# A change to a kernel

A Trainium2 kernel in raw Bass. Each change is traced through the code before it is run; then its result is given, and at the end why.

## The inputs

From the reference program:

~~~python
kernel_name = 'mk_adaln_d1_jaxref_r2_28e614'
~~~

The reference program's inputs, by name, type and shape:

~~~text
L0_attn_u: float32 [4, 1024, 2048]
L0_attn_Lambda_ri: float32 [64, 2]
L0_attn_p_ri: float32 [64, 2]
L0_attn_q_ri: float32 [64, 2]
L0_attn_Vc_ri: float32 [64, 64, 2]
L0_attn_Ct_ri: float32 [1, 64, 2]
L0_attn_Bp: float32 [64, 1]
L0_attn_D: float32 [1]
L0_attn_log_step: float32 [1]
L0_ffn_W: float32 [2048, 2048]
L0_ffn_bias: float32 [2048]
L0_ffn_A: float32 [16, 16, 2048]
L0_ffn_Bf: float32 [16, 2048, 16]
L0_ffn_coeffs: float32 [16]
L0_ffn_scales: float32 [16]
L0_c: float32 [4, 2048]
L0_wmod: float32 [2048, 12288]
~~~

## The kernel

This version passes the check below. Parts that the changes do not touch are left out, as marked.

~~~python
import math
from contextlib import ExitStack
import numpy as np
import concourse.bass as bass
from concourse import mybir
F32 = mybir.dt.float32
F32R = mybir.dt.float32r
ALU = mybir.AluOpType
ACT = mybir.ActivationFunctionType
AX = mybir.AxisListType
P = 128
D = 2048
ROWS = 4096
BATCH = 4
NB = D // P
G = 512
NG = ROWS // G
GPB = NG // BATCH
N_STATE = 64
NMOD = 6
SA, CA, GA, SB, CB, GB, GBIAS = range(NMOD + 1)
# ... lines 22 to 24 left out
ROUND = 1.5 * 2.0 ** 23
CONV_BANKS = 5
BANKS = 8
NE = 16 * 16
ER = NE // P
HALF = D // 2
HB = HALF // P
def semaphores(nc, ctx, names):
    return {n: ctx.enter_context(nc.semaphore(n)) for n in names.split()}
def scalar_of(t, b, c):
# ... lines 35 to 44 stand in the diff
    step((0, 0, 0))
    over_later_groups(eng, step)
def over_later_groups(eng, step):
    with eng.Fori(0, (NG - 2) // 2) as i:
        step((2 * i + 1, 1, i))
        step((2 * i + 2, 0, i + 1))
    step((NG - 1, 1, BATCH - 1))
def following(group):
    g, par, b = group
    if isinstance(g, int):
        return (g + 1, 1 - par, (g + 1) // GPB)
    return (g + 1, 1 - par, b + 1 if par == 1 else b)
def is_first(group):
    return isinstance(group[0], int) and group[0] == 0
def is_last(group):
    return isinstance(group[0], int) and group[0] == NG - 1
# ... lines 61 to 65 left out
SLICES = 4
SLICE = NB // SLICES
# ... lines 68 to 77 left out
KB = 1024
KH = D // 2
def w1_slot(n):
    slot = n % (W1_RING if n < NW1 // 2 else W1_SHORT)
# ... lines 82 to 84 left out
def phase_a(nc, io, keep):
    modT, S_hi, S_lo, ones, epsc = keep["modT"], keep["S_hi"], keep["S_lo"], keep["ones"], keep["eps"]
    with ExitStack() as ctx:
        sb = lambda n, s, d=F32: ctx.enter_context(nc.sbuf_tensor(n, s, d))
        base = nc.sbuf_base
        sb("a_slab", [P, 168 * KB // 4])
        at = lambda n, kib, s, d=F32: nc.alloc_sbuf_tensor_at(n, s, d, offset=base + int(kib * KB))
        X = [at(f"a_x{n}", 32 * n, [P, NB, G]) for n in range(2)]
        H = at("a_h", 64, [P, NB, G])
        h_hi = at("a_h_hi", 96, [P, NB, G], F32R)
        h_lo = at("a_h_lo", 128, [P, NB, G], F32R)
# ... lines 96 to 117 left out
        V = at("k_V", 138.875, [P, 2, 8])
# ... lines 119 to 129 left out
        stat = sb("a_stat", [P, 2, G])
        now = sb("a_now", [P, 2, NB])
# ... lines 132 to 136 left out
        bias = sb("m_bias", [P, NB])
        g1, g2 = (t[:].rearrange("p n b -> p (n b)").rearrange("p (b n) -> p b n", b=BATCH) for t in (ct, ce))
        conv = ctx.enter_context(nc.psum_tensor("a_conv", [P, CONV_BANKS, G], F32))
        mean = ctx.enter_context(nc.psum_tensor("a_mean", [P, G], F32))
        var = ctx.enter_context(nc.psum_tensor("a_var", [P, G], F32))
        mod = ctx.enter_context(nc.psum_tensor("m_mod", [P, SW], F32))
        s = semaphores(nc, ctx, "k_in k_b_ps k_chain k_sq_rdy k_sq2_rdy k_den k_R_rdy "
# ... lines 144 to 152 left out
        x_in = [semaphores(nc, ctx, " ".join(f"a_x_in{n}{c}" for c in range(NC))) for n in range(2)]
        x_in = [list(d.values()) for d in x_in]
        w1_in = list(semaphores(nc, ctx, " ".join(f"m_w1_in{n}" for n in range(W1_RING))).values())
        w2_in = list(semaphores(nc, ctx, " ".join(f"m_w2_in{n}" for n in range(W2_RING))).values())
        block = ctx.enter_context(nc.Block())
# ... lines 158 to 160 left out
        def _(sp):
            def load(group, c):
                g, par, _ = group
                sp.dma_start(X[par][:, c * CB4:(c + 1) * CB4, :],
                             of_group(io["x"], g, c * CB4, CB4)).then_inc(x_in[par][c], 16)
            def store(group, c):
                g, par, _ = group
                sp.wait_ge(s["a_x2_rdy"], NB * g + (c + 1) * CB4)
                sp.dma_start(of_group(io["x2"], g, c * CB4, CB4),
                             X[par][:, c * CB4:(c + 1) * CB4, :]).then_inc(s["a_x2_out"], 16)
            def store_stat(g):
                sp.wait_ge(s["a_stat_rdy"], g + 1)
                sp.dma_start(of_group(io["stat"], g, 0, 2), stat[:]).then_inc(s["a_stat_out"], 16)
            def tiles1(r):
                for k in range(NB):
                    n = NB * r + k
                    slot, _ = w1_slot(n)
                    if n >= W1_RING:
                        sp.wait_ge(s["m_w_used"], max(o for o in range(n) if w1_slot(o)[0] == slot) + 1)
                    for m in range(3):
                        sp.dma_start(w1[slot][m][:], io["wmod1"][m, r, k]).then_inc(w1_in[slot], 16)
            def tiles2(g, ks):
                for k in ks:
                    sp.wait_ge(s["m_w_used"], NW1 + NB * (g - 1) + max(k + 1 - W2_RING, 0))
# ... lines 185 to 187 left out
            def step(group):
                g = group[0]
                tiles = not is_last(group)
                if tiles:
                    tiles2(g, range(0, 4))
                store(group, 0)
                for c in range(NC):
                    if tiles:
                        tiles2(g, [4 + c])
                    if not is_last(group):
                        if c == 0:
                            sp.wait_ge(s["a_x2_out"], 16 * NC * g + 16)
                            sp.wait_ge(s["a_sum2"], (NB - 1) * (g - 1) + NB - 1)
                        sp.wait_ge(s["a_dev2"], NP2 * (g - 1) + 2 * (c + 1))
                        load(following(group), c)
                store(group, 1)
                store_stat(g - 1)
                if tiles:
                    tiles2(g, range(8, 13))
                store(group, 2)
                if tiles:
                    tiles2(g, range(13, NB))
                store(group, 3)
            first = (0, 0, 0)
            for dst, src in ((ct[:], io["cT"]), (ident[:], io["ident"]), (bias[:], io["biasT"]),
                             (ones[:], io["ones"]), (epsc[:], io["eps"])):
                sp.dma_start(dst, src).then_inc(s["m_in"], 16)
# ... lines 215 to 232 left out
        def _(pe):
            mm = nc.tensor.matmul
# ... lines 235 to 238 left out
            def cauchy_sums():
                pe.wait_ge(s["k_R_rdy"], 1)
                for h in range(2):
                    part = slice(64 * h, 64 * h + 64)
                    for j in range(NB):
                        out = conv[part, 4, 8 + 8 * j:16 + 8 * j]
                        mm(out, kt[4][part, j:KH:NB], V[part, 0, :], start=True, stop=False)
                        last = mm(out, kt[5][part, j:KH:NB], V[part, 1, :], start=False, stop=True)
# ... lines 247 to 256 left out
            def flip_strip():
                pe.wait_ge(s["k_strip_in"], 16)
                for n in range(4):
                    last = mm(conv[:, n, :], flip[:], strip[:, n * G:(n + 1) * G], start=True, stop=True)
                last.then_inc(s["k_strip_ps"], 1)
            def tile1(r, k):
# ... lines 263 to 265 left out
                slot, fills = w1_slot(n)
                pe.wait_ge(w1_in[slot], 48 * fills)
                for m in range(3):
                    last = mm(mod[32 * m:32 * m + BATCH, :], sl[:, k, :], w1[slot][m][:],
# ... lines 270 to 316 left out
            def step(group):
                g = group[0]
                for u, (j, a) in enumerate(UNITS):
                    if u == AT_MEAN2:
                        mean2(g - 1)
                    if u == AT_VAR2:
                        var2(g - 1)
                    if not is_last(group):
                        if u in AT_TILE:
                            tile2(g, AT_TILE.index(u))
                        if u == AT_MEAN1:
                            mean1(g + 1)
                        if u == AT_VAR1:
                            var1(g + 1)
                        if u == AT_TURN:
                            turn(SLICES + g, TURNS)
                    unit(g, j, a)
# ... lines 334 to 376 left out
        def _(dve):
# ... lines 378 to 472 left out
            def collect(rounds, used, n, cols):
                dve.wait_ge(s["m_w_used"], used)
                for m in range(n):
                    last = v.tensor_copy(rows[32 * m:32 * m + BATCH, 0:cols], mod[32 * m:32 * m + BATCH, 0:cols])
                last.then_inc(s["m_rows_rdy"], 1)
            def gate(dst, n):
                a, b = g1[:, :, 0:n], g2[:, :, 0:n]
                mlink = lambda ins: link(ins, "m_chain")
                v.tensor_scalar(a, dst, 0.0, 2.0, ALU.is_ge, mul)
                mlink(v.tensor_scalar(b, dst, -1.0, None, mul))
                v.tensor_scalar(a, a, -1.0, None, add)
                mlink(v.tensor_tensor(b, b, dst, ALU.max))
                mlink(v.tensor_scalar(b, b, 0.25, None, ALU.max))
                mlink(v.tensor_tensor(dst, a, b, mul))
            def slice_scalars(r):
                dve.wait_ge(s["m_turned"], r + 1)
                src = mod[:].rearrange("p (n q c) -> p n q c", n=SLICE, q=4)
                for m in range(3):
                    c0 = m * NB + r * SLICE
                    last = v.tensor_copy(modT[:, :, c0:c0 + SLICE], src[:, :, m, 0:BATCH].rearrange("p n b -> p b n"))
                last.then_inc(s["m_spread"], 1)
                dve.wait_ge(s["m_spread"], r + 1)
                comp = lambda m: modT[:, :, m * NB + r * SLICE:m * NB + (r + 1) * SLICE]
                v.tensor_scalar(comp(CA), comp(CA), 1.0, None, add).then_inc(s["m_slice_rdy"], 1)
                gate(comp(GA), SLICE)
            def sixth_scalars(group):
# ... lines 499 to 502 left out
                for n in range(TURNS):
                    dst = modT[:, :, bass.DynSlice((3 + i) * NB + (0 if par == 1 else NB // 2) + n, 4, TURNS)]
                    last = v.tensor_scalar(dst, src[:, n, :, 0:BATCH].rearrange("p q b -> p b q"), 1.0, None, mul)
                last.then_inc(s["m_spread"], 1)
            def finish_scalars():
                dve.wait_ge(s["m_spread"], SLICES + 6)
                comp = lambda m: modT[:, :, m * NB:(m + 1) * NB]
# ... lines 510 to 516 left out
            def epilogue(group, *js):
                g, par, b = group
                for j in js:
                    dve.wait_ge(s["a_conv_rdy"], NB * g + j + 1)
                    x = X[par][:, j, :]
                    v.scalar_tensor_tensor(x, conv[:, j % CONV_BANKS, :], scalar_of(modT, b, GA * NB + j), x,
                                           mul, add).then_inc(s["a_x2_rdy"], 1)
            def add_squares(g, n, rdy, chain):
                dve.wait_ge(rdy, NP2 * g + n + 1)
                t = sq[:, n % 2]
                if n == 0:
                    v.tensor_tensor(sqa[:], t[:, 0, :], t[:, 1, :], add).then_inc(chain, 1)
                    return
                base = (NB - 1) * g + 2 * n - 1
                dve.wait_ge(chain, base)
                v.tensor_tensor(sqa[:], sqa[:], t[:, 0, :], add).then_inc(chain, 1)
                dve.wait_ge(chain, base + 1)
                v.tensor_tensor(sqa[:], sqa[:], t[:, 1, :], add).then_inc(chain, 1)
            def variance2(group, ns):
                g, par, _ = group
# ... lines 537 to 549 left out
            def variance1(group, ns):
                g, par, _ = group
# ... lines 552 to 561 left out
            def finish2(g):
# ... lines 563 to 566 left out
                v.reciprocal(stat[:, 1, :], sqa[:]).then_inc(s["a_stat_rdy"], 1)
# ... lines 568 to 575 left out
            def step(group):
# ... lines 577 to 579 left out
                last = is_last(group)
# ... lines 581 to 621 left out
            first = (0, 0, 0)
# ... lines 623 to 650 left out
        def _(pool):
            v = nc.gpsimd
            def sum1(group, loads):
                g, par, _ = group
                if not is_first(group):
                    pool.wait_ge(s["a_mean1"], g)
                for n in range(1, NB):
                    if n == 1 or n % CB4 == 0:
                        pool.wait_ge(x_in[par][n // CB4], 16 * loads)
                    if n == 1:
                        v.tensor_tensor(acc1[:], X[par][:, 0, :], X[par][:, 1, :], ALU.add).then_inc(s["a_sum1"], 1)
                    else:
                        pool.wait_ge(s["a_sum1"], (NB - 1) * g + n - 1)
                        v.tensor_tensor(acc1[:], acc1[:], X[par][:, n, :], ALU.add).then_inc(s["a_sum1"], 1)
            def sum2(group, *js):
                g, par, _ = group
                for j in js:
                    pool.wait_ge(s["a_x2_rdy"], NB * g + j + 1)
                    if j == 0:
                        continue
                    if j == 1:
                        if not is_first(group):
                            pool.wait_ge(s["a_mean2"], g)
                        v.tensor_tensor(acc2[:], X[par][:, 0, :], X[par][:, 1, :], ALU.add).then_inc(s["a_sum2"], 1)
                    else:
                        pool.wait_ge(s["a_sum2"], (NB - 1) * g + j - 1)
                        v.tensor_tensor(acc2[:], acc2[:], X[par][:, j, :], ALU.add).then_inc(s["a_sum2"], 1)
            def low(g, blocks):
                for a in blocks:
                    pool.wait_ge(s["a_hi_rdy"], NB * g + a + 1)
                    v.tensor_tensor(h_lo[:, a, :], H[:, a, :], h_hi[:, a, :], ALU.subtract
                                    ).then_inc(s["a_lo_rdy"], 1)
            def step(group):
                g, par, b = group
                sum2(group, *range(0, 6))
                if not is_last(group):
                    sum1(following(group), b + 2 if par == 1 else b + 1)
                sum2(group, *range(6, NB - 1))
                if not is_last(group):
                    low(g + 1, range(0, 8))
                sum2(group, NB - 1)
                if not is_last(group):
                    low(g + 1, range(8, NB))
            first = (0, 0, 0)
# ... lines 695 to 704 stand in the diff
            low(1, range(8, NB))
            over_later_groups(pool, step)
        @block.scalar
        def _(act):
            def squares1(g, ns=range(NP2)):
                for n in ns:
                    act.wait_ge(s["a_dev1"], NP2 * g + n + 1)
                    if n >= 2:
                        act.wait_ge(s["a_sqa1"], (NB - 1) * g + 2 * (n - 2) + 1)
                    nc.scalar.activation(sq[:, n % 2], H[:, 2 * n:2 * n + 2, :], ACT.Square).then_inc(s["a_sq1_rdy"], 1)
# ... lines 715 to 718 left out
            def sigma(var_rdy, g, done):
                act.wait_ge(var_rdy, g + 1)
                nc.scalar.activation(sqa[:], var[:], ACT.Sqrt, bias=epsc[:, 0:1]).then_inc(done, 1)
            def high(g, a):
                act.wait_ge(s["a_h_rdy"], NB * g + a + 1)
                if not (isinstance(g, int) and g == 0):
                    if a < NB - 1:
                        act.wait_ge(s["a_hl_free"], (NB - 1) * (g - 1) + a + 1)
                    else:
                        act.wait_ge(s["a_conv_rdy"], NB * g)
                nc.scalar.activation(h_hi[:, a, :], H[:, a, :], ACT.Copy).then_inc(s["a_hi_rdy"], 1)
            def split(g, blocks, t):
                for n, a in enumerate(blocks):
                    act.wait_ge(s["a_u1"], NP2 * g + a // 2 + 1)
                    nc.scalar.activation(H[:, a, :], H[:, a, :], ACT.Identity, scale=t[:, CA * NB + a:CA * NB + a + 1],
                                         bias=t[:, SA * NB + a:SA * NB + a + 1]).then_inc(s["a_h_rdy"], 1)
                    if n:
                        high(g, a - 1)
# ... lines 737 to 743 stand in the diff
                g = group[0]
                squares1(g)
                sigma(s["a_var1"], g, s["a_sd1"])
                current(group)
                split(g, range(NB), now[:].rearrange("p m c -> p (m c)"))
            def step(group):
                g = group[0]
                squares2(g - 1)
                sigma(s["a_var2"], g - 1, s["a_sd2"])
                if not is_last(group):
                    prepare(following(group))
            for dst, src in ((scal[:, 0:1], io["log_step"].to_broadcast([P, 1])), (st[:], io["state"]),
                             (trig[0:64], io["trig"][0].partition_broadcast(64)),
                             (trig[64:128], io["trig"][1].partition_broadcast(64)),
                             (vc[:], io["vcT"]), (bp[:], io["bp"]), (cospj[:], io["cos_pj"]), (idft[:], io["idft"]),
# ... lines 759 to 761 left out
            nc.scalar.activation(ce[:], ct[:], ACT.Exp, scale=-1.0).then_inc(s["m_exp"], 1)
            act.wait_ge(s["k_zero_rdy"], 1)
            act.dma_start(io["kpad"][0:P].rearrange("(a b) -> a b", a=1), zero[:]).then_inc(s["k_out"], 16)
            act.wait_ge(s["k_in"], 16 * NK_IN)
            nc.scalar.activation(kt[2][:], trig[:, 0, :], ACT.Square, scale=st[:, 0:1]).then_inc(s["k_sq_rdy"], 1)
# ... lines 767 to 770 left out
            act.dma_start(io["kpad"][P:P + D].rearrange("(a b) -> a b", a=NB), KT[:]).then_inc(s["k_out"], 16)
            squares1(0, range(2, 4))
            act.wait_ge(s["k_out"], 32)
            src = io["kpad"][1:P + D]
            toeplitz = bass.AP(tensor=src.tensor, offset=src.offset, ap=[[1, P], [1, D]])
# ... lines 776 to 778 left out
            nc.scalar.activation(S_hi[:], conv[:, 0:4, :].rearrange("p b r -> p (b r)"), ACT.Copy).then_inc(s["k_hi"], 1)
            sigma(s["a_var1"], 0, s["a_sd1"])
            act.wait_ge(s["k_S_rdy"], 1)
            for r in range(SLICES):
                act.wait_ge(s["m_slice_rdy"], r + 1)
                if r == SLICES - 1:
                    act.wait_ge(s["m_w_used"], NW1)
                split(0, range(SLICE * r, SLICE * (r + 1)), modT[:, 0, :])
            prepare((1, 1, 0))
# ... lines 788 to 977 stand in the diff
                elif k < HL_RING - 1 and not is_first(group):
                    act.wait_ge(S["hl_free"], (NB - 1) * (g - 1) + NB + k - HL_RING + 1)
# ... lines 980 to 1038 stand in the diff
                        if k == NB - 1:
# ... lines 1040 to 1046 stand in the diff
        keep = {
            "modT": sb(top, "modT", [P, BATCH, (NMOD + 1) * NB]),
            "ones": sb(top, "ones", [P, P]),
            "eps": sb(top, "eps", [P, 1]),
        }
        with ExitStack() as conv:
            keep["S_hi"] = sb(conv, "S_hi", [P, D], F32R)
            keep["S_lo"] = sb(conv, "S_lo", [P, D], F32R)
            phase_a(nc, io, keep)
# ... lines 1056 to 1064 stand in the diff
    trig = np.stack([np.cos(theta), np.sin(theta)])
    trig[0, D // 2] = 0.0
    p, j, t1 = np.arange(P), np.arange(NB), np.arange(NB)
    t2 = np.arange(P)
    a = 2 * np.pi * np.outer(p, t2) / P + np.pi * p[:, None] / P
    u = (2 * np.pi * j[None, None, :] * t2[:, None, None] / D + np.pi * j[None, None, :] / D
         + 2 * np.pi * j[None, None, :] * t1[None, :, None] / NB)
    unroll = np.stack([np.cos(u), -np.sin(u)], axis=-1) / D
    return {
        "trig": trig.reshape(2, 2, D // 2).transpose(1, 0, 2),
# ... lines 1075 to 1082 left out
def kernel(**inputs):
    import concourse.bacc as bacc
    from concourse.bass_utils import run_bass_kernel_spmd
    A = {k.removeprefix("L0_"): np.asarray(v) for k, v in inputs.items()}
# ... lines 1087 to 1109 left out
    io = {n: nc.dram_tensor(f"in_{n}", a.shape, F32, kind="ExternalInput").ap() for n, a in arrays.items()}
    io["out"] = nc.dram_tensor("out", (NG, P, NB, G), F32, kind="ExternalOutput").ap()
    io["x2"] = nc.dram_tensor("x2_scratch", (NG, P, NB, G), F32).ap()
    io["stat"] = nc.dram_tensor("stat_scratch", (NG, P, 2, G), F32).ap()
    io["kpad"] = nc.dram_tensor("k_scratch", (P + D,), F32).ap()
# ... lines 1115 to 1118 left out
~~~

## The check

Each version is built for the chip and then run in the instruction-level simulator with its race detector on. The run must end, and the outputs must be finite and agree with the reference within bounds. A version can fail by a data race, a semaphore race, a deadlock, NaN or inf, wrong values, a read of memory that it has not written, or a refusal by the build. The simulator fills memory that was never written with NaN and refuses most reads of bytes that still belong to an earlier tile. The race detector takes semaphore waits and drains, with what follows from them, as order. Queue order serves between TensorE's matmuls and transposes, except in the row-tile case below; on another engine it does not order a compute instruction's write after an earlier compute instruction's read, whatever the distance. It also counts as data races, when nothing orders them, two engines on one PSUM bank and 32-partition quadrant, reads included; two matmuls from different row tiles of one tiling mode into one bank and quadrant; and two Pool instructions in which different Q7 cores both read or both write the same 16 partitions, the cores being counted from each operand's start partition. A wait on an engine's compute instruction covers its earlier compute instructions. Most reads of SBUF or PSUM bytes last written under another tensor's name are refused, padding included.

## Change 1, to the kernel above

~~~diff
--- before.py
+++ after.py
@@ -35,10 +35,10 @@
     if isinstance(b, int):
         return t[:, b, c:c + 1]
     return t[:, bass.ds(b, 1), c:c + 1].rearrange("p b c -> p (b c)")
-def entry_of(t, b, n):
+def entry_of(t, b, c, n):
     if isinstance(b, int):
-        return t[:, b, 0:n]
-    return t[:, bass.ds(b, 1), 0:n].rearrange("p b c -> p (b c)")
+        return t[:, b, c:c + n]
+    return t[:, bass.ds(b, 1), c:c + n].rearrange("p b c -> p (b c)")
 def of_group(t, g, b0, n):
     return t[bass.ds(g, 1), :, b0:b0 + n, :].rearrange("g p b r -> (g p) b r")
 def over_groups(eng, step):
@@ -695,10 +695,10 @@
             sum1(first, 1)
             for r in range(SLICES):
                 low(0, range(SLICE * r, SLICE * (r + 1)))
-                if r < SLICES - 1:
-                    sum2(first, *range(SLICE * r, SLICE * (r + 1)))
                 if r == SLICES - 2:
                     sum1(following(first), 1)
+                if r > 0:
+                    sum2(first, *range(SLICE * (r - 1), SLICE * r))
             sum2(first, 12, 13, 14)
             low(1, range(0, 8))
             sum2(first, 15)
@@ -737,7 +737,7 @@
                 high(g, blocks[-1])
             def current(group):
                 g, _, b = group
-                nc.scalar.activation(now[:].rearrange("p m c -> p (m c)"), entry_of(modT, b, 2 * NB), ACT.Copy
+                nc.scalar.activation(now[:].rearrange("p m c -> p (m c)"), entry_of(modT, b, 0, 2 * NB), ACT.Copy
                                      ).then_inc(s["a_now_rdy"], 1)
                 act.wait_ge(s["a_now_rdy"], g)
             def prepare(group):
@@ -788,190 +788,219 @@
             over_later_groups(act, step)
             squares2(NG - 1)
             sigma(s["a_var2"], NG - 1, s["a_sd2"])
-def phase_f(nc, io, keep, half):
-    W_hi, W_lo = keep["W_hi"], keep["W_lo"]
-    NT = NB * 2
-    RING = 4
+NT = NB * 2
+NH = NB // 2
+T_RING, HL_RING, O_RING = 4, 4, 4
+A_RING = 4
+PART = 4
+AHEAD = 3
+AT_FIRST = NT - 6
+AT_LOAD = 5
+def phases_f_b(nc, io, keep):
+    modT, W_hi, W_lo = keep["modT"], keep["W_hi"], keep["W_lo"]
     with ExitStack() as ctx:
-        nm = lambda n: f"f{half}_{n}"
-        sb = lambda n, s, d=F32: ctx.enter_context(nc.sbuf_tensor(nm(n), s, d))
-        wsc = sb("wsc", [P, 2, ER])
-        ws = sb("ws", [P, ER])
-        bf = sb("bf", [P, ER, HALF])
-        bf_hi = sb("bf_hi", [P, ER, HALF], F32R)
-        bf_lo = sb("bf_lo", [P, ER, HALF], F32R)
-        A = sb("A", [P, NB, ER, P])
-        A_hi = sb("A_hi", [P, 2, ER, P], F32R)
-        A_lo = sb("A_lo", [P, 2, ER, P], F32R)
-        W = sb("W", [P, RING, G])
-        ps = ctx.enter_context(nc.psum_tensor(nm("ps"), [P, BANKS, G], F32))
-        sems = {n: ctx.enter_context(nc.semaphore(nm(n))) for n in
-                "in A_in ws_rdy bf_sc bf_hi_rdy bf_lo_rdy A_hi_rdy A_lo_rdy ps_rdy sum_rdy hi_rdy lo_rdy".split()}
-        W_in = [ctx.enter_context(nc.semaphore(nm(f"W_in{n}"))) for n in range(RING)]
+        sb = lambda n, s, d=F32: ctx.enter_context(nc.sbuf_tensor(n, s, d))
+        base = nc.sbuf_base
+        sb("l_slab", [P, 76 * KB // 4])
+        at = lambda n, kib, s, d=F32: nc.alloc_sbuf_tensor_at(n, s, d, offset=base + int(kib * KB))
+        X2 = at("b_x2", 0, [P, NB, G])
+        T = at("b_t", 32, [P, T_RING, G])
+        h_hi = at("b_hi", 40, [P, HL_RING, G], F32R)
+        h_lo = at("b_lo", 48, [P, HL_RING, G], F32R)
+        stat = at("b_stat", 56, [P, GPB, 2, G])
+        O = at("b_o", 64, [P, O_RING, G])
+        bf_hi = [at(f"f{h}_bf_hi", 16 * (1 - h), [P, ER, HALF], F32R) for h in range(2)]
+        bf_lo = [at(f"f{h}_bf_lo", 16 * (1 - h) + 8, [P, ER, HALF], F32R) for h in range(2)]
+        bf = at("f_bf", 56, [P, HALF])
+        A_hi = at("f_A_hi", 60, [P, 2, ER, P], F32R)
+        A_lo = at("f_A_lo", 62, [P, 2, ER, P], F32R)
+        W = at("f_W", 64, [P, O_RING, G])
+        A = at("f_A", 72, [P, A_RING, ER, P])
+        now = sb("b_now", [P, GPB, (NMOD + 1 - SB) * NB])
+        wsc = sb("f_wsc", [P, 2, ER])
+        ws = sb("f_ws", [P, ER])
+        ps = ctx.enter_context(nc.psum_tensor("l_ps", [P, BANKS, G], F32))
+        def by_half(letter, names):
+            return [{n: ctx.enter_context(nc.semaphore(f"{letter}{h}_{n}")) for n in names.split()} for h in range(2)]
+        FS = by_half("f", "bf_in bf_sc bf_hi_rdy bf_lo_rdy A_hi_rdy A_lo_rdy ps_rdy sum_rdy hi_rdy lo_rdy "
+                          + " ".join(f"W_in{n} A_in{n}" for n in range(O_RING)))
+        BS = by_half("b", "now_rdy early_in late_in dev u h_rdy hi_rdy lo_rdy hl_free ps_rdy gated out_rdy "
+                          + " ".join(f"stored{n}" for n in range(O_RING))
+                          + " " + " ".join(f"stat_in{n}" for n in range(GPB)))
+        wsc_in = ctx.enter_context(nc.semaphore("f_wsc_in"))
+        ws_rdy = ctx.enter_context(nc.semaphore("f_ws_rdy"))
         block = ctx.enter_context(nc.Block())
+        feature = lambda half, k: (HB * (1 - half) + k) % NB
+        place = lambda half, k: (NH * half + k) % NB
+        FIRST = (0, 0, 0)
         @block.sync
         def _(sp):
-            sp.dma_start(wsc[:], io["wsc"]).then_inc(sems["in"], 16)
-            sp.dma_start(bf[:], io["bf"][half]).then_inc(sems["in"], 16)
-            sp.dma_start(A[:], io["A"]).then_inc(sems["A_in"], 16)
-            for n in range(NT):
-                d, c = divmod(n, 2)
-                if n >= RING:
-                    sp.wait_ge(sems["hi_rdy"], n - RING + 1)
-                    sp.wait_ge(sems["lo_rdy"], n - RING + 1)
-                sp.dma_start(W[:, n % RING, :], io["W"][half, d, :, c * G:(c + 1) * G]).then_inc(W_in[n % RING], 16)
-        @block.tensor
-        def _(pe):
-            pe.wait_ge(sems["bf_hi_rdy"], 1)
-            pe.wait_ge(sems["bf_lo_rdy"], 1)
-            for n in range(NT):
-                d, c = divmod(n, 2)
-                if c == 0:
-                    pe.wait_ge(sems["A_hi_rdy"], d + 1)
-                    pe.wait_ge(sems["A_lo_rdy"], d + 1)
-                if n >= BANKS:
-                    pe.wait_ge(sems["sum_rdy"], n - BANKS + 1)
-                out = ps[:, n % BANKS, :]
+            def load(half, group, k0, sem):
+                for k in range(k0, k0 + NH, PART):
+                    sp.dma_start(X2[:, place(half, k):place(half, k) + PART, :],
+                                 of_group(io["x2"], group[0], feature(half, k), PART)).then_inc(sem, 16)
+            def load_early(half, group):
+                g, par, _ = group
+                sp.dma_start(stat[:, par], of_group(io["stat"], g, 0, 2)).then_inc(BS[half][f"stat_in{par}"], 16)
+                load(half, group, 0, BS[half]["early_in"])
+            def load_A(half, d):
+                S = FS[half]
+                if d >= A_RING:
+                    sp.wait_ge(S["A_hi_rdy"], d - A_RING + 1)
+                    sp.wait_ge(S["A_lo_rdy"], d - A_RING + 1)
+                sp.dma_start(A[:, d % A_RING], io["A"][:, d]).then_inc(S[f"A_in{d % A_RING}"], 16)
+            def fold_inputs(half):
+                S = FS[half]
+                for d in range(A_RING):
+                    load_A(half, d)
                 for e in range(ER):
-                    cols = slice(c * G, (c + 1) * G)
-                    nc.tensor.matmul(out, A_hi[:, d % 2, e, :], bf_hi[:, e, cols], start=(e == 0), stop=False)
-                    nc.tensor.matmul(out, A_hi[:, d % 2, e, :], bf_lo[:, e, cols], start=False, stop=False)
-                    mm = nc.tensor.matmul(out, A_lo[:, d % 2, e, :], bf_hi[:, e, cols], start=False,
-                                          stop=(e == ER - 1))
-                mm.then_inc(sems["ps_rdy"], 1)
+                    if e == 0 and half > 0:
+                        sp.wait_ge(BS[half - 1]["u"], NB * (NG - 1))
+                    if e > 0:
+                        sp.wait_ge(S["bf_lo_rdy"], e)
+                    sp.dma_start(bf[:], io["bf"][half, :, e, :]).then_inc(S["bf_in"], 16)
+            def fold(half):
+                S = FS[half]
+                for d in range(NB):
+                    if d >= A_RING:
+                        load_A(half, d)
+                    if d == AT_LOAD:
+                        sp.wait_ge(S["bf_lo_rdy"], ER)
+                        if half > 0:
+                            sp.wait_ge(BS[half - 1]["out_rdy"], HB * NG)
+                        load_early(half, FIRST)
+                    for c in range(2):
+                        n = 2 * d + c
+                        slot = n % O_RING
+                        if n >= O_RING:
+                            sp.wait_ge(S["hi_rdy"], n - O_RING + 1)
+                            sp.wait_ge(S["lo_rdy"], n - O_RING + 1)
+                        elif half > 0:
+                            sp.wait_ge(BS[half - 1][f"stored{slot}"], 16 * NG * (HB // O_RING))
+                        sp.dma_start(W[:, slot, :], io["W"][half, d, :, c * G:(c + 1) * G]
+                                     ).then_inc(S[f"W_in{slot}"], 16)
+                sp.wait_ge(S["ps_rdy"], NT)
+                load(half, FIRST, NH, BS[half]["late_in"])
+            def step(half, group):
+                g, S = group[0], BS[half]
+                if not is_last(group):
+                    sp.wait_ge(S["dev"], NB * g + NH)
+                    load_early(half, following(group))
+                elif half == 0:
+                    fold_inputs(1)
+                for o in range(HB):
+                    sp.wait_ge(S["out_rdy"], HB * g + o + 1)
+                    sp.dma_start(of_group(io["out"], g, half * HB + o, 1), O[:, o % O_RING:o % O_RING + 1, :]
+                                 ).then_inc(S[f"stored{o % O_RING}"], 16)
+                if not is_last(group):
+                    load(half, following(group), NH, S["late_in"])
+            sp.dma_start(wsc[:], io["wsc"]).then_inc(wsc_in, 16)
+            fold_inputs(0)
+            for half in range(2):
+                fold(half)
+                over_groups(sp, lambda group: step(half, group))
+            for half in range(2):
+                for n in range(O_RING):
+                    sp.wait_ge(BS[half][f"stored{n}"], 16 * NG * (HB // O_RING))
         @block.vector
         def _(dve):
             v = nc.vector
-            dve.wait_ge(sems["in"], 32)
-            v.tensor_tensor(ws[:], wsc[:, 0, :], wsc[:, 1, :], ALU.mult).then_inc(sems["ws_rdy"], 1)
-            dve.wait_ge(sems["ws_rdy"], 1)
-            for e in range(ER):
-                v.tensor_scalar(bf[:, e, :], bf[:, e, :], ws[:, e:e + 1], None, ALU.mult).then_inc(sems["bf_sc"], 1)
-            dve.wait_ge(sems["bf_hi_rdy"], 1)
-            v.tensor_tensor(bf_lo[:], bf[:], bf_hi[:], ALU.subtract).then_inc(sems["bf_lo_rdy"], 1)
-            def a_low(d):
-                dve.wait_ge(sems["A_hi_rdy"], d + 1)
-                v.tensor_tensor(A_lo[:, d % 2], A[:, d], A_hi[:, d % 2], ALU.subtract).then_inc(sems["A_lo_rdy"], 1)
-            a_low(0)
-            a_low(1)
-            for n in range(NT):
-                d, c = divmod(n, 2)
-                dve.wait_ge(sems["ps_rdy"], n + 1)
-                dve.wait_ge(W_in[n % RING], 16 * (n // RING + 1))
-                v.tensor_tensor(W[:, n % RING, :], W[:, n % RING, :], ps[:, n % BANKS, :],
-                                ALU.add).then_inc(sems["sum_rdy"], 1)
-                if c == 1 and d + 2 < NB:
-                    a_low(d + 2)
-        @block.scalar
-        def _(act):
-            act.wait_ge(sems["bf_sc"], ER)
-            nc.scalar.activation(bf_hi[:], bf[:], ACT.Copy).then_inc(sems["bf_hi_rdy"], 1)
-            act.wait_ge(sems["A_in"], 16)
-            def a_high(d):
-                if d >= 2:
-                    act.wait_ge(sems["ps_rdy"], 2 * (d - 1))
-                nc.scalar.activation(A_hi[:, d % 2], A[:, d], ACT.Copy).then_inc(sems["A_hi_rdy"], 1)
-            a_high(0)
-            a_high(1)
-            for n in range(NT):
-                d, c = divmod(n, 2)
-                if c == 0 and d >= 1 and d + 1 < NB:
-                    a_high(d + 1)
-                act.wait_ge(sems["sum_rdy"], n + 1)
-                nc.scalar.activation(W_hi[:, d, c * G:(c + 1) * G], W[:, n % RING, :], ACT.Copy
-                                     ).then_inc(sems["hi_rdy"], 1)
-        @block.gpsimd
-        def _(pool):
-            for n in range(NT):
-                d, c = divmod(n, 2)
-                cols = slice(c * G, (c + 1) * G)
-                pool.wait_ge(sems["hi_rdy"], n + 1)
-                nc.gpsimd.tensor_tensor(W_lo[:, d, cols], W[:, n % RING, :], W_hi[:, d, cols],
-                                        ALU.subtract).then_inc(sems["lo_rdy"], 1)
-def phase_b(nc, io, keep, half):
-    modT, W_hi, W_lo = keep["modT"], keep["W_hi"], keep["W_lo"]
-    order = [(HB * (1 - half) + n) % NB for n in range(NB)]
-    T_RING, HL_RING, O_RING = 4, 4, 4
-    NH = NB // 2
-    PART = 4
-    AHEAD = 3
-    with ExitStack() as ctx:
-        nm = lambda n: f"b{half}_{n}"
-        sb = lambda n, s, d=F32: ctx.enter_context(nc.sbuf_tensor(nm(n), s, d))
-        X2 = sb("x2", [P, NB, G])
-        T = sb("t", [P, T_RING, G])
-        h_hi = sb("hi", [P, HL_RING, G], F32R)
-        h_lo = sb("lo", [P, HL_RING, G], F32R)
-        stat = sb("stat", [P, GPB, 2, G])
-        O = sb("o", [P, O_RING, G])
-        now = sb("now", [P, GPB, (NMOD + 1) * NB])
-        ps = ctx.enter_context(nc.psum_tensor(nm("ps"), [P, BANKS, G], F32))
-        S = {n: ctx.enter_context(nc.semaphore(nm(n))) for n in
-             "now_rdy early_in late_in dev u h_rdy hi_rdy lo_rdy hl_free ps_rdy gated out_rdy".split()}
-        stat_in = [ctx.enter_context(nc.semaphore(nm(f"stat_in{n}"))) for n in range(GPB)]
-        stored = [ctx.enter_context(nc.semaphore(nm(f"stored{n}"))) for n in range(O_RING)]
-        block = ctx.enter_context(nc.Block())
-        @block.sync
-        def _(sp):
-            def load(group, k0, sem):
-                for k in range(k0, k0 + NH, PART):
-                    sp.dma_start(X2[:, k:k + PART, :], of_group(io["x2"], group[0], order[k], PART)
-                                 ).then_inc(sem, 16)
-            def load_early(group):
-                g, par, _ = group
-                sp.dma_start(stat[:, par], of_group(io["stat"], g, 0, 2)).then_inc(stat_in[par], 16)
-                load(group, 0, S["early_in"])
-            def step(group):
-                g = group[0]
-                if not is_last(group):
-                    sp.wait_ge(S["dev"], NB * g + NH)
-                    load_early(following(group))
-                for o in range(HB):
-                    sp.wait_ge(S["out_rdy"], HB * g + o + 1)
-                    sp.dma_start(of_group(io["out"], g, half * HB + o, 1), O[:, o % O_RING:o % O_RING + 1, :]
-                                 ).then_inc(stored[o % O_RING], 16)
-                if not is_last(group):
-                    load(following(group), NH, S["late_in"])
-            load_early((0, 0, 0))
-            load((0, 0, 0), NH, S["late_in"])
-            over_groups(sp, step)
-            for n in range(O_RING):
-                sp.wait_ge(stored[n], 16 * NG * (HB // O_RING))
-        @block.vector
-        def _(dve):
-            v = nc.vector
-            def step(group):
+            def a_low(half, d):
+                S = FS[half]
+                dve.wait_ge(S["A_hi_rdy"], d + 1)
+                v.tensor_tensor(A_lo[:, d % 2], A[:, d % A_RING], A_hi[:, d % 2], ALU.subtract
+                                ).then_inc(S["A_lo_rdy"], 1)
+            def fold(half):
+                S = FS[half]
+                for e in range(ER):
+                    dve.wait_ge(S["bf_in"], 16 * (e + 1))
+                    v.tensor_scalar(bf[:], bf[:], ws[:, e:e + 1], None, ALU.mult).then_inc(S["bf_sc"], 1)
+                    dve.wait_ge(S["bf_hi_rdy"], e + 1)
+                    v.tensor_tensor(bf_lo[half][:, e, :], bf[:], bf_hi[half][:, e, :], ALU.subtract
+                                    ).then_inc(S["bf_lo_rdy"], 1)
+                if half > 0:
+                    dve.wait_ge(BS[half - 1]["u"], NB * NG)
+                a_low(half, 0)
+                a_low(half, 1)
+                for n in range(NT):
+                    d, c = divmod(n, 2)
+                    if n == AT_FIRST:
+                        normalize(half, FIRST, range(AHEAD))
+                    dve.wait_ge(S["ps_rdy"], n + 1)
+                    dve.wait_ge(S[f"W_in{n % O_RING}"], 16 * (n // O_RING + 1))
+                    v.tensor_tensor(W[:, n % O_RING, :], W[:, n % O_RING, :], ps[:, n % BANKS, :],
+                                    ALU.add).then_inc(S["sum_rdy"], 1)
+                    if c == 1 and d + 2 < NB:
+                        a_low(half, d + 2)
+            def normalize(half, group, ks):
                 g, par, b = group
+                S = BS[half]
                 loads = g // GPB + 1 if isinstance(g, int) else (b + 1)
-                for k in range(NB):
+                for k in ks:
                     n = NB * g + k
                     if k == 0:
-                        dve.wait_ge(stat_in[par], 16 * loads)
+                        dve.wait_ge(S[f"stat_in{par}"], 16 * loads)
                         dve.wait_ge(S["early_in"], 32 * (g + 1))
+                        if is_first(group) and half > 0:
+                            dve.wait_ge(BS[half - 1]["lo_rdy"], NB * NG)
                     if k == NH:
                         dve.wait_ge(S["late_in"], 32 * (g + 1))
                     if not (is_first(group) and k < T_RING):
                         dve.wait_ge(S["lo_rdy"], n - T_RING + 1)
                     t = T[:, k % T_RING, :]
-                    v.tensor_tensor(t, X2[:, k, :], stat[:, par, 0, :], ALU.subtract).then_inc(S["dev"], 1)
+                    v.tensor_tensor(t, X2[:, place(half, k), :], stat[:, par, 0, :], ALU.subtract).then_inc(S["dev"], 1)
                     dve.wait_ge(S["dev"], n + 1)
                     v.tensor_tensor(t, t, stat[:, par, 1, :], ALU.mult).then_inc(S["u"], 1)
-            over_groups(dve, step)
+            dve.wait_ge(wsc_in, 16)
+            v.tensor_tensor(ws[:], wsc[:, 0, :], wsc[:, 1, :], ALU.mult).then_inc(ws_rdy, 1)
+            dve.wait_ge(ws_rdy, 1)
+            for half in range(2):
+                fold(half)
+                normalize(half, FIRST, range(AHEAD, NB))
+                over_later_groups(dve, lambda group: normalize(half, group, range(NB)))
         @block.scalar
         def _(act):
-            def modulate(group, k):
+            comp = lambda m: (m - SB) * NB
+            def a_high(half, d):
+                S = FS[half]
+                act.wait_ge(S[f"A_in{d % A_RING}"], 16 * (d // A_RING + 1))
+                if d >= 2:
+                    act.wait_ge(S["ps_rdy"], 2 * (d - 1))
+                nc.scalar.activation(A_hi[:, d % 2], A[:, d % A_RING], ACT.Copy).then_inc(S["A_hi_rdy"], 1)
+            def fold_inputs(half):
+                S = FS[half]
+                for e in range(ER):
+                    act.wait_ge(S["bf_sc"], e + 1)
+                    nc.scalar.activation(bf_hi[half][:, e, :], bf[:], ACT.Copy).then_inc(S["bf_hi_rdy"], 1)
+                if half > 0:
+                    act.wait_ge(BS[half - 1]["u"], NB * NG)
+                a_high(half, 0)
+                a_high(half, 1)
+            def fold(half):
+                S = FS[half]
+                for n in range(NT):
+                    d, c = divmod(n, 2)
+                    if c == 0 and d >= 1 and d + 1 < NB:
+                        a_high(half, d + 1)
+                    if n == AT_FIRST:
+                        split(half, FIRST, range(AHEAD))
+                    act.wait_ge(S["sum_rdy"], n + 1)
+                    nc.scalar.activation(W_hi[:, d, c * G:(c + 1) * G], W[:, n % O_RING, :], ACT.Copy
+                                         ).then_inc(S["hi_rdy"], 1)
+            def modulate(half, group, k):
                 g, par, b = group
+                S = BS[half]
                 if k == 0:
-                    nc.scalar.activation(now[:, par, :], entry_of(modT, b, (NMOD + 1) * NB), ACT.Copy
+                    nc.scalar.activation(now[:, par, :], entry_of(modT, b, SB * NB, (NMOD + 1 - SB) * NB), ACT.Copy
                                          ).then_inc(S["now_rdy"], 1)
                     act.wait_ge(S["now_rdy"], g + 1)
                 act.wait_ge(S["u"], NB * g + k + 1)
                 t = T[:, k % T_RING, :]
-                nc.scalar.activation(t, t, ACT.Identity, scale=now[:, par, CB * NB + order[k]:CB * NB + order[k] + 1],
-                                     bias=now[:, par, SB * NB + order[k]:SB * NB + order[k] + 1]
-                                     ).then_inc(S["h_rdy"], 1)
-            def high(group, k):
-                g = group[0]
+                cb, sbias = comp(CB) + feature(half, k), comp(SB) + feature(half, k)
+                nc.scalar.activation(t, t, ACT.Identity, scale=now[:, par, cb:cb + 1],
+                                     bias=now[:, par, sbias:sbias + 1]).then_inc(S["h_rdy"], 1)
+            def high(half, group, k):
+                g, S = group[0], BS[half]
                 act.wait_ge(S["h_rdy"], NB * g + k + 1)
                 if k >= HL_RING:
                     act.wait_ge(S["hl_free"], (NB - 1) * g + k - HL_RING + 1)
@@ -980,59 +1009,105 @@
                 elif not is_first(group):
                     act.wait_ge(S["ps_rdy"], HB * g)
                 nc.scalar.activation(h_hi[:, k % HL_RING, :], T[:, k % T_RING, :], ACT.Copy).then_inc(S["hi_rdy"], 1)
-            def split(group, ks):
+            def split(half, group, ks):
                 for k in ks:
-                    modulate(group, k)
-                    high(group, k)
-            def gate(group, o):
+                    modulate(half, group, k)
+                    high(half, group, k)
+            def gate(half, group, o):
                 g, par, _ = group
+                S = BS[half]
                 blk = half * HB + o
                 act.wait_ge(S["ps_rdy"], HB * g + o + 1)
                 if not (is_first(group) and o < O_RING):
-                    act.wait_ge(stored[o % O_RING], 16 * ((HB // O_RING) * g + o // O_RING))
+                    act.wait_ge(S[f"stored{o % O_RING}"], 16 * ((HB // O_RING) * g + o // O_RING))
+                elif o == 0:
+                    act.wait_ge(FS[half]["lo_rdy"], NT)
                 nc.scalar.activation(O[:, o % O_RING, :], ps[:, o, :], ACT.Identity,
-                                     scale=now[:, par, GB * NB + blk:GB * NB + blk + 1],
-                                     bias=now[:, par, GBIAS * NB + blk:GBIAS * NB + blk + 1]
+                                     scale=now[:, par, comp(GB) + blk:comp(GB) + blk + 1],
+                                     bias=now[:, par, comp(GBIAS) + blk:comp(GBIAS) + blk + 1]
                                      ).then_inc(S["gated"], 1)
-            def step(group):
-                split(group, range(AHEAD, NB))
+            def step(half, group):
+                split(half, group, range(AHEAD, NB))
                 if not is_last(group):
-                    split(following(group), range(AHEAD))
+                    split(half, following(group), range(AHEAD))
+                elif half == 0:
+                    fold_inputs(1)
                 for o in range(HB):
-                    gate(group, o)
-            split((0, 0, 0), range(AHEAD))
-            over_groups(act, step)
+                    gate(half, group, o)
+            fold_inputs(0)
+            for half in range(2):
+                fold(half)
+                over_groups(act, lambda group: step(half, group))
         @block.gpsimd
         def _(pool):
-            def low(group, ks):
+            def fold(half):
+                S = FS[half]
+                for n in range(NT):
+                    d, c = divmod(n, 2)
+                    cols = slice(c * G, (c + 1) * G)
+                    if n == AT_FIRST:
+                        low(half, FIRST, range(AHEAD))
+                    pool.wait_ge(S["hi_rdy"], n + 1)
+                    nc.gpsimd.tensor_tensor(W_lo[:, d, cols], W[:, n % O_RING, :], W_hi[:, d, cols],
+                                            ALU.subtract).then_inc(S["lo_rdy"], 1)
+            def low(half, group, ks):
+                S = BS[half]
                 for k in ks:
                     pool.wait_ge(S["hi_rdy"], NB * group[0] + k + 1)
                     nc.gpsimd.tensor_tensor(h_lo[:, k % HL_RING, :], T[:, k % T_RING, :], h_hi[:, k % HL_RING, :],
                                             ALU.subtract).then_inc(S["lo_rdy"], 1)
-            def step(group):
-                low(group, range(AHEAD, NB))
+            def step(half, group):
+                S = BS[half]
+                low(half, group, range(AHEAD, NB))
                 if not is_last(group):
-                    low(following(group), range(AHEAD))
+                    low(half, following(group), range(AHEAD))
                 for o in range(HB):
                     pool.wait_ge(S["gated"], HB * group[0] + o + 1)
-                    nc.gpsimd.tensor_tensor(O[:, o % O_RING, :], O[:, o % O_RING, :], X2[:, NH + o, :],
+                    nc.gpsimd.tensor_tensor(O[:, o % O_RING, :], O[:, o % O_RING, :], X2[:, place(half, NH + o), :],
                                             ALU.add).then_inc(S["out_rdy"], 1)
-            low((0, 0, 0), range(AHEAD))
-            over_groups(pool, step)
+            for half in range(2):
+                fold(half)
+                over_groups(pool, lambda group: step(half, group))
         @block.tensor
         def _(pe):
             mm = nc.tensor.matmul
-            def step(group):
-                g = group[0]
+            def fold(half):
+                S = FS[half]
+                pe.wait_ge(S["bf_hi_rdy"], ER)
+                pe.wait_ge(S["bf_lo_rdy"], ER)
+                for n in range(NT):
+                    d, c = divmod(n, 2)
+                    if c == 0:
+                        pe.wait_ge(S["A_hi_rdy"], d + 1)
+                        pe.wait_ge(S["A_lo_rdy"], d + 1)
+                    if n >= BANKS:
+                        pe.wait_ge(S["sum_rdy"], n - BANKS + 1)
+                    elif half > 0:
+                        pe.wait_ge(BS[half - 1]["gated"], HB * (NG - 1) + n + 1)
+                    out = ps[:, n % BANKS, :]
+                    cols = slice(c * G, (c + 1) * G)
+                    hi, lo = bf_hi[half], bf_lo[half]
+                    for e in range(ER):
+                        mm(out, A_hi[:, d % 2, e, :], hi[:, e, cols], start=(e == 0), stop=False)
+                        mm(out, A_hi[:, d % 2, e, :], lo[:, e, cols], start=False, stop=False)
+                        last = mm(out, A_lo[:, d % 2, e, :], hi[:, e, cols], start=False, stop=(e == ER - 1))
+                    last.then_inc(S["ps_rdy"], 1)
+            def step(half, group):
+                g, S = group[0], BS[half]
                 for k in range(NB):
+                    if is_first(group):
+                        pe.wait_ge(FS[half]["lo_rdy"], 2 * (feature(half, k) + 1))
                     pe.wait_ge(S["hi_rdy"], NB * g + k + 1)
                     pe.wait_ge(S["lo_rdy"], NB * g + k + 1)
                     hi, lo = h_hi[:, k % HL_RING, :], h_lo[:, k % HL_RING, :]
                     for o in range(HB):
-                        if k == 0 and not is_first(group):
-                            pe.wait_ge(S["gated"], HB * (g - 1) + o + 1)
+                        if k == 0:
+                            if is_first(group):
+                                pe.wait_ge(FS[half]["sum_rdy"], NT - BANKS + o + 1)
+                            else:
+                                pe.wait_ge(S["gated"], HB * (g - 1) + o + 1)
                         cols = slice(o * P, (o + 1) * P)
-                        w_hi, w_lo = W_hi[:, order[k], cols], W_lo[:, order[k], cols]
+                        w_hi, w_lo = W_hi[:, feature(half, k), cols], W_lo[:, feature(half, k), cols]
                         mm(ps[:, o, :], w_hi, hi, start=(k == 0), stop=False)
                         mm(ps[:, o, :], w_hi, lo, start=False, stop=False)
                         last = mm(ps[:, o, :], w_lo, hi, start=False, stop=(k == NB - 1))
@@ -1040,7 +1115,9 @@
                             last.then_inc(S["ps_rdy"], 1)
                     if k < NB - 1:
                         last.then_inc(S["hl_free"], 1)
-            over_groups(pe, step)
+            for half in range(2):
+                fold(half)
+                over_groups(pe, lambda group: step(half, group))
 def build(nc, io):
     with ExitStack() as top:
         sb = lambda ctx, n, s, d=F32: ctx.enter_context(nc.sbuf_tensor(n, s, d))
@@ -1056,9 +1133,7 @@
         with ExitStack() as layer:
             keep["W_hi"] = sb(layer, "W_hi", [P, NB, HALF], F32R)
             keep["W_lo"] = sb(layer, "W_lo", [P, NB, HALF], F32R)
-            for half in range(2):
-                phase_f(nc, io, keep, half)
-                phase_b(nc, io, keep, half)
+            phases_f_b(nc, io, keep)
 def shape_tables():
     l = np.arange(D)
     theta = np.pi * l / D
~~~

### Trace

1. Hunks in order.
 - `entry_of` gains a start column `c`.
 - Pool prologue of phase A: `sum2` of slices 0-2 of group 0 moves one slice later, and `sum1` of group 1 runs before that of slice 1 (`acc1`, `acc2`, `h_lo`).
 - `current` passes `0, 2 * NB`.
 - `phase_f` and `phase_b` become one block, `phases_f_b`. It has a 76 KiB slab with aliased tensors, one PSUM tensor `l_ps`, semaphores per half, and `place`/`feature` for X2. `bf` is loaded per `e`, A through a ring of 4, and `now` shrinks to 4 components.
 - sync, vector, scalar, gpsimd and tensor streams run fold 0, groups 0, fold 1, groups 1. Part of the first group sits inside the fold at n = 26.
 - `build` calls it once.

2. `entry_of`: modT has 7*16 = 112 columns. `current` takes 0:32 as before. `modulate` takes 48:112, 64 columns, and `now` is `[P, 2, 64]`. `comp(CB)` = 16, `comp(GBIAS)` = 48, so the last column read is 63. The shapes agree.

3. Pool prologue. New order: low 0-3; low 4-7, sum2 0-3; low 8-11, sum1(1), sum2 4-7; low 12-15, sum2 8-11; then 12, 13, 14. The sum2 sequence stays 0..15, so the `a_sum2` counts hold. Can it deadlock? Everything now ahead of `sum1` or a `low` is a subset of what stood ahead of it before, and a delayed `sum2` waits, beside Pool's own `a_sum2`, only on `a_x2_rdy`, whose visible DVE increment waits on `a_conv_rdy`. Did the old sum2 wait protect bytes under `h_lo`? `low` still waits `a_hi_rdy`. That follows ACT's `k_S_rdy`, `m_slice_rdy` r+1 and, for slice 3, `m_w_used` NW1, which cover the early tables and w1 tiles. The complete alias list is left out, so this closes on the printed lines only.

4. Space, in bytes: W_hi + W_lo 131072, slab 77824, modT 1792, ones 512, eps 4, now 512, wsc 16, ws 8. The sum is 211740. The Trainium skill's SBUF page gives 224 - 16 = about 208 KiB, leaving about 1,100. Padding the three small tensors to 32 bytes adds under 100. It fits.

5. Slab map in KiB: X2 0-32, T 32-40, h_hi 40-48, h_lo 48-56, stat 56-64, O 64-72. Aliases: bf_hi/bf_lo of half 0 at 16-32 and of half 1 at 0-16; bf 56-60 (stat[0]); A_hi 60-62 and A_lo 62-64 (stat[1]); W 64-72 (O). A at 72-76 is alone and ends at the slab's end.

6. Half 0 entry. `load_early` at d = 5 fills X2 slots 0-7 (0-16) and stat[0]. bf_hi[0] starts at 16, and bf is finished by `sp.wait_ge(S["bf_lo_rdy"], ER)`, which follows ACT's read through `bf_hi_rdy`. Late slots 8-15 lie over bf_hi[0]; `sp.wait_ge(S["ps_rdy"], NT)` precedes them. stat[1] for group 1 comes later on the same sequencer, so PE's reads of A_hi/A_lo are done.

7. Features: half 0 k = 0 gives feature 8 in slot 0; k = 8 gives feature 0 in slot 8. Half 1 k = 0 gives feature 0 in slot 8; k = 8 gives feature 8 in slot 0. Residual `place(half, NH + o)` is slot 8+o with feature o for half 0, and slot o with feature 8+o for half 1. Each matches the output block `half * HB + o`. Early slots never hold the residual, so reloading after `dev` ≥ NB*g + 8 is safe.

8. Fold rings. A d = 4 reuses slot 0 after `A_hi_rdy` 1 and `A_lo_rdy` 1; ACT waits `A_in0` ≥ 32. d = 14 is issued after hi_rdy and lo_rdy reached 24, and ACT needs it at n = 26, having already finished 25. A_lo slot 0 for d = 2: DVE waits `A_hi_rdy` 3, ACT waited `ps_rdy` 2, so PE has finished. W n = 4 waits hi_rdy 1 and lo_rdy 1. n = 31 waits 28 of each. No two increments are outstanding on one slot's semaphore.

9. n = 26: is there a cycle? ACT runs `a_high(14)` first, which frees DVE's `a_low(14)` at the end of n = 25. DVE then normalizes k = 0..2 from the early load, ACT splits, Pool lows, and only then does sum 27 proceed. T slots 0-2 and h_hi slots 0-2 are fresh in half 0, so nothing waits on PE. Closed.

10. Fold to groups. PE at first k = 0, o waits `sum_rdy` 25 + o: fold n = 24 + o was the last user of bank o. Weights wait `lo_rdy` 2*(feature+1), for k = 0 of half 0 that is 18, and 32 at k = 7. O over W: gate o = 0 waits `FS[half]["lo_rdy"]` NT, which follows every read of W. First-group o = 4 waits stored0 ≥ 16.

11. Half 0 to half 1, buffers.
 - bf over stat[0]: group 6 is the last with par 0; `u` ≥ 112 covers groups 0-6.
 - bf_hi[1] over X2 slots 0-3: ACT waits `bf_sc` 1, issued by DVE after all of group 7, and a wait covers DVE's earlier instructions. bf_lo[1] over slots 4-7 is DVE's own write; its `dev` waits order its reads. Pool reads only slots 8-15 in half 0.
 - A_hi/A_lo over stat[1]: ACT and DVE both wait `u` ≥ 128.
 - A ring: SP had waited `ps_rdy` 32 of half 0, which covers both readers.
 - W over O: each first slot waits `stored` ≥ 16*8*2 = 256, all stores of that slot.
 - X2 8-15: `out_rdy` 64 covers Pool and, by the chain, DVE. X2 0-7 waits half 1's `ps_rdy` NT.

12. Remaining reuse in half 1. PSUM bank n waits `gated` 56 + n + 1. T waits `lo_rdy` 128. h_hi: ACT's last gate waited `ps_rdy` 64, so PE has read everything; h_lo and W_lo follow ACT's new hi_rdy. ACT rewriting `now[:, 0]` after its own group-6 gates: is queue order alone relied on? No: `sum_rdy` of fold 1 follows `ps_rdy`, and PE had waited `gated` 64. Closed.

13. Deadlock at the last group of half 0. SP enters `fold_inputs(1)` before group 7's stores and blocks on `bf_lo_rdy` 1. That needs DVE through group 7, hence Pool lows, ACT splits and PE hl_free. PE's start of group 7 needs gates of group 6, which need stores up to group 6 o = 3, issued in SP's previous step. The late load of group 7 was also issued there. ACT takes bf_sc and bf_hi before its group 7 gates. Gates 0-3 of group 7 need stored ≥ 224, group 6's. Gates 4-7 need group 7's stores, which SP issues once bf_lo_rdy 1 arrives; ACT's `a_high` needs only A_in and u 128. No cycle.

14. Counts under the loop: group (2i+1, 1, i) waits stat_in1 ≥ 16(i+1), and (2i+2, 0, i+1) waits stat_in0 ≥ 16(i+2); both match. Semaphores: 36 + 36 + 2 = 74, below the 256 on the core, of which some are reserved. `io["bf"][half, :, e, :]` and `io["A"][:, d]` give [P, 1024] and [P, 2, 128], matching the tiles. Engines: Pool touches no PSUM. Final stores of both halves are waited.

15. Every aliased range and every handover closes on a wait, and no cycle was found. The riskiest new access is bf_hi[1] written over X2 slots 0-3 while group 7 is in flight, closed by `act.wait_ge(S["bf_sc"], e + 1)`. What stays open is the hidden layout in phase A beside the moved Pool sums, and the thin space margin. The forecast is a pass.

Verdict before the run: it passes the check (chance of passing: 85 in 100).

### Result

The version passed the check.

## Why change 1 passed

A near version deadlocked:

~~~text
DeadlockException: Deadlock detected!
simulate(): machine quiescent with 24 timeline(s) still parked — deadlock:
  core 0 I-10439: parked on SemWait { wait: SyncWait { sync_type: semaphore, id: 176, ant_name: Some("f0_A_hi_rdy"), wait_mode: sem_ge_imm, wait_value: Some(15), wait_reg: None }, receive_overhead_ns: 12 }
  core 0 I-6313: parked on SemWait { wait: SyncWait { sync_type: semaphore, id: 180, ant_name: Some("f0_hi_rdy"), wait_mode: sem_ge_imm, wait_value: Some(27), wait_reg: None }, receive_overhead_ns: 0 }
[cut]
~~~

From that version to this one:

~~~diff
--- before.py
+++ after.py
@@ -981,8 +981,8 @@
                 for n in range(NT):
                     d, c = divmod(n, 2)
+                    if c == 0 and d >= 1 and d + 1 < NB:
+                        a_high(half, d + 1)
                     if n == AT_FIRST:
                         split(half, FIRST, range(AHEAD))
-                    if c == 0 and d >= 1 and d + 1 < NB:
-                        a_high(half, d + 1)
                     act.wait_ge(S["sum_rdy"], n + 1)
                     nc.scalar.activation(W_hi[:, d, c * G:(c + 1) * G], W[:, n % O_RING, :], ACT.Copy
~~~

The easiest place to break was n = `AT_FIRST` = 26, where first-group work enters the fold. At the end of n = 25 (d = 12), DVE calls `a_low(half, 14)`, which waits `A_hi_rdy` ≥ 15. Only ACT's `a_high(half, 14)` supplies that, and ACT issues it at n = 26 (d = 13). This version places it before `split(half, FIRST, range(AHEAD))`, so DVE passes, normalizes k = 0..2, and raises the `u` that the split waits on.

The near version put the split first. ACT then waited for `u` ≥ 1, which DVE raises only after `a_low(half, 14)`, while DVE waited for ACT's a_high: a cycle. The message fits. `f0_A_hi_rdy` at 15 is the value that DVE's `a_low(half, 14)` waits for; PE's wait at d = 14 has the same value, so the line alone does not tell the two apart. `f0_hi_rdy` at 27 is likely SP's ring wait for n = 30 (30 - 4 + 1), a consequence. The printed part does not name the engines or show the `u` wait.

The deciding rule comes from the code: each engine block issues in its written order, so a wait must not stand ahead of the increment on which its own producer depends.

A_hi slot 0 is still protected, since `a_high(14)` waits `ps_rdy` ≥ 26. Its A tile is loaded by SP ahead of n = 28, after `hi_rdy` and `lo_rdy` reach 24.

The trace in hindsight. The forecast was right, and step 9 decided it: `a_high(14)` first "frees DVE's `a_low(14)`", the exact order the near version lacked.

One clause of step 9 is false: "Pool lows, and only then does sum 27 proceed". DVE's n = 26 add follows its own `normalize`, then `ps_rdy` ≥ 27 and `W_in2` ≥ 112. It waits neither for ACT's split nor for Pool's lows. The verdict stands.

Step 3 rested on left-out alias lines of phase A. The pass settles that doubt, and step 4's thin space margin, for the build and simulator; a chip run was not run.

To carry over. When one stage's first work is inserted inside another stage's loop on several engines, check at the insertion index that each engine issues the increments its partners need to reach their inserted work before it waits on that work.
